# A change to a kernel

A Trainium2 kernel in raw Bass. Each change is traced through the code before it is run; then its result is given, and at the end why.

## The inputs

From the reference program:

~~~python
kernel_name = 'mk_gnn_ffn_d2_gnn_r8_1ed52c'
~~~

The reference program's inputs, by name, type and shape:

~~~text
x: float32 [6250, 256]
src: int32 [106250]
dst: int32 [106250]
edge_weight: float32 [106250]
L0_gnn_W6: float32 [256, 256]
L0_gnn_b6: float32 [256]
L0_gnn_W7: float32 [256, 256]
L0_gnn_b7: float32 [256]
L0_gnn_Wp: float32 [256, 256]
L0_gnn_bp: float32 [256]
L0_ffn_Wr: float32 [256, 8]
L0_ffn_br: float32 [8]
L0_ffn_W1: float32 [8, 256, 512]
L0_ffn_b1: float32 [8, 512]
L0_ffn_W2: float32 [8, 512, 256]
L0_ffn_b2: float32 [8, 256]
L0_ffn_gamma: float32 [256]
L0_ffn_beta: float32 [256]
L1_gnn_W1: float32 [256, 256]
L1_gnn_b1: float32 [256]
L1_gnn_W2: float32 [256, 256]
L1_gnn_b2: float32 [256]
L1_ffn_gate_w: float32 [256, 8]
L1_ffn_gate_b: float32 [8]
L1_ffn_w1: float32 [8, 256, 1024]
L1_ffn_b1: float32 [8, 1024]
L1_ffn_w2: float32 [8, 1024, 256]
L1_ffn_b2: float32 [8, 256]
~~~

## The kernel

This version passes the check below. Parts that the changes do not touch are left out, as marked.

~~~python
import concourse.bass as bass
from concourse import mybir
from contextlib import ExitStack
N = 6250
D = 256
NE = 106250
P = 128
NT = -(-N // P)
NP = NT * P
LAST = N - (NT - 1) * P
U = 7
NI = NT // U
KC = D // P
ROW1 = D + 4
Q = 4
RS_ = 8
BG = 16
NB = -(-NE // (P * P))
NC = -(-(-(-NE // P)) // (BG * Q)) * BG * Q
NGR = NC // Q
GI = NGR // BG
AHEAD = 4
W = 64
NPW = NP + W
HB = 4
NG = -(-NE // (P * P)) * P // Q
BK = 4
EC = NB * P
# ... lines 29 to 31 left out
CAP = -(-(5 * N) // (4 * E1))
RB = -(-CAP // P)
LASTR = CAP - (RB - 1) * P
HALF = (CAP + 1) // 2
DUMP = E1 * CAP
CLEAR = -(-DUMP // (16 * P))
GT = U * P
EPS_LN = 1e-5
EPS_DEG = 1e-12
class Count:
    def __init__(self, sem, base=0):
        self.sem, self.base, self.k, self.i, self.per = sem, base, 0, None, 0
    def tell(self, ins, n=1):
        ins.then_inc(self.sem, n)
        self.k += n
        return ins
    def now(self, back=0):
        v = self.base + self.k - back
        return v if self.i is None else v + self.per * self.i
    def enter(self, i, per):
        self.base += self.k
        self.k, self.i, self.per = 0, i, per
    def check(self):
        assert self.k == self.per, (self.k, self.per)
    def leave(self, trips):
        self.base += self.per * trips
        self.k, self.i = 0, None
def gnn_ffn(nc, x, src, dst, edge_weight, W6, b6, W7, b7, Wp, bp, Wr, br, W1a, b1a, W2a, b2a, gamma, beta,
            G1, g1, G2, g2, gate_w, gate_b, w1, b1, w2, b2, out):
    f32, i32, u32, i16, bf16 = (mybir.dt.float32, mybir.dt.int32, mybir.dt.uint32, mybir.dt.int16, mybir.dt.bfloat16)
    ALU, ACT, AX, ENG = mybir.AluOpType, mybir.ActivationFunctionType, mybir.AxisListType, mybir.EngineType
    def ts(t, w):
        return bass.ds(t * w, w)
    def a_node(t):
        return t.with_bounds(min_val=0, max_val=N)
    tab1 = nc.dram_tensor("tab1", [NP, ROW1], f32).ap()
    tab2 = nc.dram_tensor("tab2", [NP, D], f32).ap()
    tab3 = nc.dram_tensor("tab3", [NP, D], f32).ap()
    tab4 = nc.dram_tensor("tab4", [NP, D], f32).ap()
    slots_x = nc.dram_tensor("slots_x", [DUMP + NP, D], f32).ap()
    slots_y = nc.dram_tensor("slots_y", [DUMP, D], f32).ap()
    meta_d = nc.dram_tensor("meta_d", [2, EC], f32).ap()
    tab1_v = tab1.rearrange("(t p) d -> p t d", p=P)
    ctx = ExitStack()
    with ctx:
        def sb(name, shape, dt=f32):
            return ctx.enter_context(nc.sbuf_tensor(name, shape, dt))
        def sem(name):
            return ctx.enter_context(nc.semaphore(name))
        X = sb("X", [P, NT * D])
        ACC = sb("ACC", [P, KC * NPW])
        WORK = sb("WORK", [P, 14912])
        SRC = sb("SRC", [P, EC], i32)
        DST = sb("DST", [P, EC])
        EW = sb("EW", [P, EC])
        NRM = sb("NRM", [P, EC])
        XIN = sb("XIN", [P, U * D])
        XT = sb("XT", [P, U * D])
        WA = sb("WA", [P, KC * D])
        WB = sb("WB", [P, KC * D])
        WC = sb("WC", [P, KC * D])
        BA = sb("BA", [P, D])
        BB = sb("BB", [P, D])
        BC = sb("BC", [P, D])
        GAM = sb("GAM", [P, D])
        BET = sb("BET", [P, D])
        IDN = sb("IDN", [P, P])
        ONE = sb("ONE", [P, P])
        TRI = sb("TRI", [P, P])
        BASE = sb("BASE", [1, NG], i32)
        EXTRA = sb("EXTRA", [1, NG], i32)
        EXF = sb("EXF", [1, NG])
        IOTA = sb("IOTA", [P, P], i16)
        VALID = sb("VALID", [P, NT])
        MV = sb("MV", [P, NT * 2])
        RS = sb("RS", [P, NT])
        SD = sb("SD", [P, NT])
        DEGI = sb("DEGI", [P, NT])
        DINV = sb("DINV", [P, NT])
        DOX = sb("DOX", [P, NT * 4])
# ... lines 112 to 115 left out
        SSQ = sb("SSQ", [P, NT])
        NRV = sb("NRV", [P, NT])
        IDS = sb("IDS", [P, NT], i32)
        IDY = sb("IDY", [P, NT], i32)
        DIE = sb("DIE", [P, 4 * Q])
        DIX = sb("DIX", [P, Q])
        DRX = sb("DRX", [P, Q])
        PRD = sb("PRD", [P, 4 * Q])
        DRT = sb("DRT", [P, 4 * Q])
        DRI = sb("DRI", [P, 4 * Q])
        B7C = sb("B7C", [P, KC])
        RSD = sb("RSD", [P, NT])
        OPR = sb("OPR", [P, NT])
        NMR = sb("NMR", [P, NT])
        EPSL = sb("EPSL", [P, 1])
        EPSD = sb("EPSD", [P, 1])
        ZERO = sb("ZERO", [P, 1])
        SM = sb("SM", [1, 128])
        EXI = sb("EXI", [1, 4], i32)
        WAB = sb("WAB", [P, 2])
        MNT = sb("MNT", [P, KC])
        WRS = sb("WRS", [P, KC * E0])
        GWS = sb("GWS", [P, KC * E1])
        CNT = sb("CNT", [P, NT])
        GBS = sb("GBS", [P, E1])
        B1S = sb("B1S", [P, 2 * FC0])
        B1L = sb("B1L", [P, E1 * FC1])
        PSA = ctx.enter_context(nc.psum_tensor("PSA", [P, 8 * 512], f32))
        PS = [PSA[:, b * 512:(b + 1) * 512] for b in range(8)]
        def slot_t(u):
            return PS[u % BK][:, 0:D]
        def slot_o(u):
            return PS[BK + u % BK][:, 0:D]
        def gap(u):
            return BK if u >= BK else U - last_use(u) + u
        def last_use(u):
            return max(v for v in range(U) if v % BK == u % BK)
        at = [0]
        def carve(n):
            at[0] += n
            return ACC[:, at[0] - n:at[0]]
        E_SRC, E_DST = carve(EC).bitcast(i32), carve(EC).bitcast(i32)
        E_W, E_SF, E_DF = carve(EC), carve(EC), carve(EC)
        TEMP, TEMP_I = carve(2 * NB), carve(2 * NB).bitcast(i32)
        S_HI, S_LO, D_HI, D_LO = (carve(EC // 2).bitcast(i16) for _ in range(4))
        T_I = carve(EC).bitcast(i32)
        W_1, W_2, W_3 = E_W, E_SF, E_DF
        NH = 8 * NT
        DLO, HI = carve(HB * Q * P // 2).bitcast(bf16), carve(HB * Q * NH // 2).bitcast(bf16)
        SLO = XIN[:, 0:HB * Q * P // 2].bitcast(bf16)
        HT = XIN[:, 1024:1024 + 6 * NT]
        assert at[0] <= KC * NPW
        ROWS = [WORK[:, j * ROW1:(j + 1) * ROW1] for j in range(RS_ * Q)]
        DEGO = WORK[:, 0:RS_ * Q * ROW1].rearrange("p (j w) -> p j w", w=ROW1)
        DIB = WORK[:, RS_ * Q * ROW1:RS_ * Q * ROW1 + NPW]
        DIB_END = DIB[:, NP:NPW]
        ZB = WORK[:, 14912 - D:14912]
        ZB16 = ZB.bitcast(bf16)
        ROWDG = [WORK[:, 4096:4608], WORK[:, 4608:5120]]
        assert RS_ * Q * ROW1 + NPW <= 14912 - D
        SUMS = ACC[:, :].rearrange("p (c n) -> p c n", c=KC)
        SEL = [XIN[:, k * Q * W:(k + 1) * Q * W] for k in range(7)] + [XT[:, 0:Q * W]]
        SELX, SELD, DEGS = (XT[:, k * Q * W:(k + 1) * Q * W] for k in (1, 2, 3))
        META = XT[:, :]
        GMIN, GMAX = XIN[:, 0:NG], XIN[:, NG:2 * NG]
        TT = WORK[:, 0:2 * U * D]
        TU = WORK[:, 2 * U * D:3 * U * D]
        H7T = [WORK[:, 5376 + k * KC * GT:5376 + (k + 1) * KC * GT] for k in range(2)]
        HID = [XIN, XT]
# ... lines 185 to 189 left out
        YT = ACC[:, 512:512 + U * D]
        YN = ACC[:, 2560:2560 + U * D]
        H1 = WORK[:, 0:FC1 * CAP]
        XT1 = WORK[:, 7824:7824 + KC * CAP]
        YS = WORK[:, 9780:9780 + 2 * RB * D]
        W1L = ACC[:, 0:2 * KC * F1]
        W2L = ACC[:, 4096:4096 + 2 * FC1 * D]
        RBF = ACC[:, 8192:8192 + 2 * RB * D]
        B2L = [GAM, BET]
        YV = WORK[:, 0:U * D]
        YC = WORK[:, U * D:2 * U * D]
        YE = WORK[:, 2 * U * D:3 * U * D]
        YM = WORK[:, 3 * U * D:4 * U * D].bitcast(i32)
        NX = NT * E1
        LG, TA, OH, CU, TO, PA, PB_, E8, E8I = (WORK[:, k * NX:(k + 1) * NX] for k in range(9))
        MX, SE, PRB, IXF, POS, KEP, SLT, DMP, NIDI, NID = (WORK[:, 9 * NX + k * 64:9 * NX + k * 64 + NT]
                                                          for k in range(10))
        SCL = NRM[:, 0:NT]
# ... lines 208 to 214 left out
        s_diag, s_dib, s_dibd = sem("diagonals_ready"), sem("degree_rows_summed"), sem("degree_rows_ready")
        s_dost, s_accz, s_zf = sem("degree_column_stored"), sem("sums_cleared"), sem("slots_cleared")
        s_var, s_std = sem("variances_ready"), sem("deviations_ready")
        s_xin, s_xtp, s_xt = sem("tile_in"), sem("tile_transposed"), sem("transposed_tile_copied")
        s_mm, s_od, s_stg = sem("product_ready"), sem("product_taken"), sem("tile_stored")
        s_st = [sem(f"stores_of_batch_{k}") for k in range(2)]
        s_put = sem("tile_staged")
# ... lines 222 to 229 left out
        s_u2, s_a2 = sem("second_product"), sem("second_product_biased")
        s_u3, s_h7, s_d3, s_a3 = sem("third_up"), sem("third_hidden"), sem("third_product"), sem("third_added")
        s_xn, s_xb = sem("node_sums_begun"), sem("node_sums_biased")
        s_u5, s_a5, s_u6, s_a6 = sem("fifth_product"), sem("fifth_taken"), sem("sixth_product"), sem("sixth_added")
        s_nrv = sem("length_scales_ready")
        s_mean, s_rl, s_e1, s_x1 = sem("mean_ready"), sem("route_logits"), sem("exp_input"), sem("exp_done")
        s_ex, s_wab, s_wabp = sem("experts_chosen"), sem("expert_weights_row"), sem("expert_weights_spread")
        s_fw, s_fws = sem("chosen_experts_loaded"), sem("chosen_experts_scaled")
        s_up, s_hid = sem("up_product"), sem("hidden_ready")
# ... lines 239 to 253 left out
        s_dv = sem("vector_steps")
        dve = Count(s_dv)
        block = ctx.enter_context(nc.Block())
        RT, FA, SG = range(3)
        seq_in = {k: NT * n for n, k in enumerate([RT, FA, SG])}
        seq_xt = {k: NT * n for n, k in enumerate([FA, SG])}
        seq_mm = {FA: 0}
        TAB1, TAB2, TAB3, TAB4 = range(4)
        NU = 2 * FC0 * 2
        NU1 = FC1 * 2
        PARTS = ((0, RB - 1, P), (RB - 1, RB, LASTR))
        ND = -(-NT // 4)
        def per_tile(v, width):
            return v.rearrange("p (t a) -> p t a", a=1).to_broadcast([P, NT, width])
        def by_expert(v):
            return v.rearrange("p (t e) -> p t e", e=E1)
        def by_block(v):
            return v.rearrange("p (c n) -> p c n", c=KC)
        def stage(t):
            s = t % (2 * U)
            return TT[:, s * D:(s + 1) * D]
        def slot_8(t):
            return PS[t % 8][:, 0:D]
        def node_tile(t, c):
            return ACC[:, c * NPW + t * P:c * NPW + (t + 1) * P]
        @block.sync
        def _(sp):
# ... lines 281 to 313 left out
            def store_table(k, tab):
                for i in range(NI):
                    b = i % 2
                    for u in range(U):
                        t = U * i + u
                        sp.wait_ge(s_put, NT * k + t + 1)
                        sp.dma_start(tab[t * P:(t + 1) * P, 0:D], stage(t)).then_inc(s_st[b], 16)
                    if i:
                        sp.wait_ge(s_st[1 - b], 16 * U * ((4, 3)[1 - b] * k + (i - 1) // 2 + 1))
                        sp.sem_inc(s_stg, U)
                sp.wait_ge(s_st[0], 16 * U * 4 * (k + 1))
                sp.sem_inc(s_stg, U)
# ... lines 326 to 360 left out
            def store_y(e):
                k = e % 2
                sp.wait_ge(s_1y, RB * (e + 1))
                for r0, r1, rows in PARTS:
                    sp.dma_start(slots_y[e * CAP + r0 * P:e * CAP + (r1 - 1) * P + rows, :]
                                 .rearrange("(r p) d -> p r d", p=rows),
                                 YS[0:rows, (k * RB + r0) * D:(k * RB + r1) * D].rearrange("p (r d) -> p r d", d=D))\
                        .then_inc(s_ys[k], 16)
            def load_expert(e):
                k = e % 2
                sp.dma_start(W1L[:, k * KC * F1:(k + 1) * KC * F1].rearrange("p (k f) -> p k f", k=KC),
                             w1[e].rearrange("(k p) f -> p k f", p=P)).then_inc(s_lw[k], 16)
                sp.dma_start(W2L[:, k * FC1 * D:(k + 1) * FC1 * D].rearrange("p (k f) -> p k f", k=FC1),
                             w2[e].rearrange("(k p) f -> p k f", p=P)).then_inc(s_lw[k], 16)
                sp.dma_start(B2L[k][:, :], b2[e:e + 1, :].to_broadcast([P, D])).then_inc(s_lw[k], 16)
# ... lines 376 to 391 left out
            for g in range(NI):
                sp.wait_ge(s_fin, g + 1)
                tiles = min(U, NT - 1 - U * g)
                sp.dma_start(out[U * g * P:(U * g + tiles) * P, :].rearrange("(t p) d -> p t d", p=P),
                             X[:, U * g * D:(U * g + tiles) * D].rearrange("p (t d) -> p t d", d=D)).then_inc(s_out, 16)
            sp.dma_start(out[(NT - 1) * P:N, :], X[0:LAST, (NT - 1) * D:NT * D]).then_inc(s_out, 16)
            sp.wait_ge(s_out, 16 * (NI + 1))
        @block.gpsimd
        def _(po):
# ... lines 401 to 412 left out
            def gather_edges(layer, tab, width):
                for g in range(NGR):
                    n = NGR * layer + g
                    if n >= RS_:
                        po.wait_ge(s_free, 4 + n - RS_ + 1)
                    for k in range(Q):
                        c = Q * g + k
                        po.indirect_dma_start(
                            out=ROWS[c % (RS_ * Q)][:, 0:width], out_offset=None, in_=tab[:, :],
                            in_offset=bass.IndirectOffsetOnAxis(ap=SRC[:, c:c + 1].bitcast(u32), axis=0))\
                            .then_inc(s_row[g % RS_], 16)
            def table_stored(k):
                po.wait_ge(s_stg, NT * (k + 1))
            def clear_behind(products, k):
                for i in range(NI):
                    po.wait_ge(products, U * (i + 1))
                    end = GT * (i + 1) if i < NI - 1 else NPW
                    po.memset(SUMS[:, :, GT * i:end], 0.0).then_inc(s_accz, 1)
            with po.Fori(0, NC // (HB * Q)) as i:
                for h in range(HB):
# ... lines 433 to 439 left out
            po.wait_ge(s_histd, 1)
            po.memset(ACC[:, :], 0.0).then_inc(s_accz, 1)
            table_stored(TAB1)
            po.wait_ge(s_dost, 16)
            po.wait_ge(s_dibd, ND)
            gather_edges(0, tab1, ROW1)
            clear_behind(s_u2, 1)
            table_stored(TAB2)
            gather_edges(1, tab2, D)
            po.wait_ge(s_od, U + seq_mm[FA] + NT)
            po.wait_ge(s_var, 3)
            po.memset(ACC[:, :], 0.0).then_inc(s_accz, 1)
            table_stored(TAB3)
            gather_edges(2, tab3, D)
            clear_behind(s_u5, 3)
            table_stored(TAB4)
            gather_edges(3, tab4, D)
            po.wait_ge(s_wfree, 1)
            po.iota(NIDI.bitcast(i32), pattern=[[P, NT]], base=0, channel_multiplier=1).then_inc(s_nid, 1)
            po.iota(E8I.bitcast(i32), pattern=[[0, NT], [1, E1]], base=0, channel_multiplier=0).then_inc(s_nid, 1)
# ... lines 460 to 475 left out
        def _(pe):
# ... lines 477 to 486 left out
            def transpose_tile(k, i, u):
                n, m = seq_in[k] + U * i + u, seq_xt[k] + U * i + u
                pe.wait_ge(s_xin, n + 1)
                pe.wait_ge(s_xt, U + m + 1 - gap(u))
                for c in range(KC):
                    last = pe.transpose(slot_t(u)[:, c * P:(c + 1) * P], XIN[:, u * D + c * P:u * D + (c + 1) * P],
                                        IDN[:, :])
                last.then_inc(s_xtp, 1)
            pe.wait_ge(s_es, 1)
            pe.wait_ge(s_w, 48)
            HSRC, HDST = PS[0][:, 0:3 * NT], PS[1][:, 0:4 * NT]
# ... lines 498 to 512 left out
            for g in range(ND):
                w = P * min(4, NT - 4 * g)
                pe.wait_ge(s_diag, g + 1)
                if g >= 2:
                    pe.wait_ge(s_dibd, g - 1)
                pe.matmul(PS[2 + g % 2][:, 0:w], ONE[:, :], ROWDG[g % 2][:, 0:w], start=True, stop=True)\
                    .then_inc(s_dib, 1)
            more = pe.alloc_register("more_windows")
            pe.reg_mov(more, 1)
            def sum_edges(layer):
                with pe.Fori(0, GI) as i:
                    for k in range(BG):
                        g, q, h = BG * i + k, k % RS_, k % 4
                        def product(chosen):
                            for j in range(Q):
                                rows = ROWS[q * Q + j]
                                for c in range(KC):
                                    last = pe.matmul(PS[KC * h + c][:, 0:W], rows[:, c * P:(c + 1) * P],
                                                     chosen[:, j * W:(j + 1) * W], start=(j == 0), stop=(j == Q - 1))
                            return last
                        _, (extra,) = nc.values_load_multi_w_load_instructions(
                            EXTRA[0:1, bass.ds(g, 1)], engines=(ENG.PE,), min_val=0, max_val=NP // W,
                            skip_runtime_bounds_check_because="a count of windows of nodes")
                        pe.wait_ge(s_free, NGR * layer + g + 1)
                        pe.wait_ge(s_row[q], 16 * Q * (NGR // RS_ * layer + BG // RS_ * i + k // RS_ + 1))
                        if layer < 2:
                            pe.wait_ge(s_scl, NGR * layer + g + 1)
                        else:
                            pe.wait_ge(s_sel, (NGR + AHEAD) * (layer - 1) + g + 1)
                        product(SEL[q]).then_inc(s_p, 1)
                        with pe.If(extra > 0):
                            with pe.Fori(0, extra):
                                pe.wait_ge(s_mx, pe.snap(more))
                                product(SELX).then_inc(s_pe, 1)
                                pe.reg_add(more, more, 1)
                            pe.nop()
                pe.wait_ge(s_free, 4 + NGR * (layer + 1))
            def tile_products(w, used, taken):
                for t in range(NT):
                    if t >= 8:
                        pe.wait_ge(taken, t - 8 + 1)
                    for c in range(KC):
                        last = pe.matmul(slot_8(t), node_tile(t, c), w[:, c * D:(c + 1) * D],
                                         start=(c == 0), stop=(c == KC - 1))
                    last.then_inc(used, 1)
            pe.wait_ge(s_span, 1)
            sum_edges(0)
            tile_products(WA, s_u2, s_a2)
            pe.wait_ge(s_a2, NT)
            sum_edges(1)
            def third_up(i):
                for n in range(4 * i, 4 * i + 4):
                    hf, fo = n // 2 % 2, n % 2
                    if n >= 4:
                        pe.wait_ge(s_h7, n - 3)
                    at_n = GT * i + hf * (GT // 2)
                    for c in range(KC):
                        last = pe.matmul(PS[n % 4][:, 0:GT // 2], WB[:, c * D + fo * P:c * D + (fo + 1) * P],
                                         SUMS[:, c:c + 1, at_n:at_n + GT // 2].rearrange("p c n -> p (c n)"),
                                         start=(c == 0), stop=(c == KC - 1))
                    last.then_inc(s_u3, 1)
            def third_down(i):
                pe.wait_ge(s_h7, 4 * (i + 1))
                for u in range(U):
                    t = U * i + u
                    if t >= BK:
                        pe.wait_ge(s_a3, t - BK + 1)
                    for c in range(KC):
                        last = pe.matmul(slot_o(t), H7T[i % 2][:, c * GT + u * P:c * GT + (u + 1) * P],
                                         WC[:, c * D:(c + 1) * D], start=(c == 0), stop=(c == KC - 1))
                    last.then_inc(s_d3, 1)
# ... lines 584 to 607 left out
            with pe.Fori(0, NI) as i:
                pe.wait_ge(s_hid, NU * i + NU)
                for u in range(U):
                    transpose_tile(FA, i, u)
                pe.wait_ge(s_xt, U + seq_xt[FA] + U * i + U)
                for q in range(NU):
                    fe, hf = q // 2, q % 2
# ... lines 615 to 623 left out
                for u in range(U):
                    pe.wait_ge(s_od, U + seq_mm[FA] + U * i + u + 1 - gap(u))
                    for fe in range(2 * FC0):
                        last = pe.matmul(slot_o(u), H0[:, fe * GT + u * P:fe * GT + (u + 1) * P],
                                         W2S[:, fe * D:(fe + 1) * D], start=(fe == 0), stop=(fe == 2 * FC0 - 1))
                    last.then_inc(s_mm, 1)
            pe.wait_ge(s_od, U + seq_mm[FA] + NT)
            sum_edges(2)
            pe.wait_ge(s_w2, 64)
            tile_products(WA, s_u5, s_a5)
            pe.wait_ge(s_a5, NT)
            sum_edges(3)
            tile_products(WB, s_u6, s_a6)
            pe.wait_ge(s_a6, NT)
            pe.sem_inc(s_gate, U)
            with pe.Fori(0, NI) as i:
# ... lines 640 to 651 left out
            for e in range(E1):
# ... lines 653 to 656 left out
                for r in range(RB):
                    rows = min(P, CAP - r * P)
                    if r >= BK:
                        pe.wait_ge(s_1x, RB * e + r - BK + 1)
                    for c in range(KC):
                        last = pe.transpose(PS[r % BK][:, c * P:c * P + rows],
# ... lines 663 to 677 left out
                for r in range(RB):
                    rows = min(P, CAP - r * P)
                    if e or r >= BK:
                        pe.wait_ge(s_1y, RB * e + r - BK + 1)
                    for f in range(FC1):
                        last = pe.matmul(PS[BK + r % BK][0:rows, 0:D],
# ... lines 684 to 688 left out
        def _(ac):
            ac.sem_inc(s_xt, U)
            def deviation(n):
                ac.wait_ge(s_var, n)
                ac.activation(SD[:, :].rearrange("p (t a) -> p t a", a=1),
                              MV[:, :].rearrange("p (t c) -> p t c", c=2)[:, :, 1:2],
                              ACT.Sqrt, bias=EPSL[:, :]).then_inc(s_std, 1)
            def copy_transposed(k, i, func, into):
                for u in range(U):
                    ac.wait_ge(s_xtp, U + seq_in[k] + U * i + u + 1)
                    if k == SG:
                        ac.wait_ge(s_gate, U * i + u + 1)
                    ac.activation(into(u), by_block(slot_t(u)), func).then_inc(s_xt, 1)
            def to_slot(u):
                return by_block(XT[:, u * D:(u + 1) * D])
# ... lines 704 to 720 left out
            def roots(g, k):
                h = slice(Q * (k % 4), Q * (k % 4 + 1))
                ac.wait_ge(s_prd, g + 1)
                ac.activation(DRT[:, h], PRD[:, h], ACT.Sqrt, bias=EPSD[:, :]).then_inc(s_dr, 1)
            def scale_selection(layer, g, k):
                if layer:
                    ac.wait_ge(s_sel, g + 1)
                else:
                    ac.wait_ge(s_nm, g + 1)
                for j in range(Q):
                    part = SEL[k % RS_][:, j * W:(j + 1) * W]
                    last = ac.activation(part, part, ACT.Copy, scale=NRM[:, bass.ds(Q * g + j, 1)])
                last.then_inc(s_scl, 1)
# ... lines 734 to 747 left out
            for t in range(NT):
                i = t // U
                ac.wait_ge(s_a2, t + 1)
                if i >= 2:
                    ac.wait_ge(s_stg, NT * TAB2 + U * (i - 1))
                ac.activation(stage(t), TU[:, t % U * D:(t % U + 1) * D], ACT.Relu).then_inc(s_put, 1)
            with ac.Fori(0, GI) as i:
                for k in range(BG):
# ... lines 756 to 771 left out
            def to_block(u):
                return by_block(XT0)[:, :, u * P:(u + 1) * P]
            def gelus(i):
                for q in range(NU):
                    fe, hf = q // 2, q % 2
                    ac.wait_ge(s_up, NU * i + q + 1)
                    ac.activation(H0[:, fe * GT + hf * (GT // 2):fe * GT + (hf + 1) * (GT // 2)],
                                  PS[q % 4][:, 0:GT // 2], ACT.Gelu, bias=B1S[:, fe:fe + 1]).then_inc(s_hid, 1)
            def deviation_of_7(n):
                ac.wait_ge(s_v7, n)
                ac.activation(NR7[:, :].rearrange("p (u a) -> p u a", a=1),
                              MV7[:, :].rearrange("p (u c) -> p u c", c=2)[:, :, 1:2],
                              ACT.Sqrt, bias=EPSL[:, :]).then_inc(s_d7, 1)
# ... lines 785 to 790 left out
                deviation_of_7(i)
            deviation_of_7(NI)
            deviation(3)
            for t in range(NT):
                ac.wait_ge(s_xn, t + 1)
                x_t = X[:, t * D:(t + 1) * D]
                ac.activation(x_t, x_t, ACT.Identity, bias=NMR[:, t:t + 1]).then_inc(s_xb, 1)
            def lengths(i):
                ac.wait_ge(s_sq, i + 1)
                ac.activation(NRV[:, U * i:U * (i + 1)], SSQ[:, U * i:U * (i + 1)], ACT.Sqrt).then_inc(s_nr, 1)
            def stage_scaled(i):
                ac.wait_ge(s_nrv, i + 1)
                for u in range(U):
                    t = U * i + u
                    if i >= 2 and u == 0:
                        ac.wait_ge(s_stg, NT * TAB4 + U * (i - 1))
                    ac.activation(stage(t), HID[i % 2][:, u * D:(u + 1) * D], ACT.Copy, scale=NRV[:, t:t + 1])\
                        .then_inc(s_put, 1)
            lengths(0)
            for i in range(NI):
                if i + 1 < NI:
                    lengths(i + 1)
                stage_scaled(i)
            deviation(4)
            with ac.Fori(0, NI) as i:
                copy_transposed(SG, i, ACT.Copy, to_slot)
            ac.wait_ge(s_ei, 1)
# ... lines 818 to 838 left out
        def _(ve):
            def settle():
                ve.wait_ge(s_dv, dve.now())
            def hold(semaphore, value):
                ve.wait_ge(semaphore, value)
                ve.sem_inc(s_vtick, 1)
            step = dve.tell
            def loop(start, trips, per, body):
                with ve.Fori(start, trips) as i:
                    dve.enter(i - start if start else i, per)
                    body(i)
                    dve.check()
                dve.leave(trips - start)
            def tile(v, i, u):
                return v[:, ts(U * i + u, D)]
            def slot(v, u):
                return v[:, u * D:(u + 1) * D]
            def normalized(into, i, u):
                t = U * i + u
                return ve.tensor_scalar(into, tile(X, i, u), MV[:, bass.ds(2 * t, 1)], RS[:, bass.ds(t, 1)],
                                        ALU.subtract, ALU.mult)
            def moments(i):
                hold(s_dv, dve.now())
                for u in range(U):
                    last = ve.bn_stats(ST7[:, u * 6:(u + 1) * 6], tile(X, i, u))
                step(last)
                hold(s_dv, dve.now())
                for u in range(U):
                    last = ve.bn_aggr(MV7[:, 2 * u:2 * u + 2], ST7[:, u * 6:(u + 1) * 6])
                step(last)
                settle()
                step(ve.tensor_copy(MV[:, ts(i, 2 * U)], MV7[:, :]))
            def reciprocal_deviation(n):
                settle()
                ve.sem_inc(s_var, 1)
                ve.wait_ge(s_std, n)
                step(ve.reciprocal(RS[:, :], SD[:, :]))
                settle()
            def feed(k, i, make):
                for u in range(U):
                    ve.wait_ge(s_xtp, seq_in[k] + U * i + u + 1)
                    make(slot(XIN, u), i, u).then_inc(s_xin, 1)
            def feed_normalized(k, i):
                feed(k, i, normalized)
            def fed(k, i, consume):
                with_next = i is not None
                return with_next
# ... lines 886 to 943 left out
            def bits(into, values, width, i, h):
                ins = ve.tensor_tensor(
                    into, IOTA[:, 0:width].rearrange("p (a n) -> p a n", a=1).to_broadcast([P, Q, width]),
                    values[:, bass.ds(HB * Q * i + Q * h, Q)].rearrange("p (j a) -> p j a", a=1)
                    .to_broadcast([P, Q, width]), ALU.is_equal)
                return ins
            def onehots(i):
                for h in range(HB):
                    lows, highs = slice(h * Q * P, (h + 1) * Q * P), slice(h * Q * NH, (h + 1) * Q * NH)
                    hi = HI[:, highs].rearrange("p (j m) -> p j m", m=NH)
                    ve.wait_ge(s_hist, HB * i + h + 1)
                    bits(hi[:, :, 0:NT], D_HI, NT, i, h)
                    bits(hi[:, :, 7 * NT:8 * NT], S_HI, NT, i, h)
                    bits(SLO[:, lows].rearrange("p (j n) -> p j n", n=P), S_LO, P, i, h)
                    bits(DLO[:, lows].rearrange("p (j n) -> p j n", n=P), D_LO, P, i, h).then_inc(s_hot, 1)
# ... lines 959 to 1005 left out
            def load_window(g, k):
                for into, row_of, most in ((base_of, BASE, N), (extra_of, EXTRA, NP // W)):
                    ve.reg_mov(into[k % RS_], nc.values_load_multi_w_load_instructions(
                        row_of[0:1, bass.ds(g, 1)], engines=(ENG.DVE,), min_val=0, max_val=most,
                        skip_runtime_bounds_check_because="nodes and windows of nodes")[1][0])
            def edges(v, g):
                return v[:, bass.ds(Q * g, Q)]
            def quad(v, k):
                return v[:, Q * (k % 4):Q * (k % 4 + 1)]
            def by_edge(v):
                return v.rearrange("p (j a) -> p j a", a=1)
            def by_window(v):
                return v.rearrange("p (j n) -> p j n", n=W)
            def select(into, places):
                return ve.tensor_tensor(
                    by_window(into), IOTA[:, 0:W].rearrange("p (a n) -> p a n", a=1).to_broadcast([P, Q, W]),
                    by_edge(places).to_broadcast([P, Q, W]), ALU.is_equal)
            def degrees_of(into, chosen, first):
                return ve.tensor_tensor(
                    by_window(into), by_window(chosen),
                    DIB[:, bass.ds(first, W)].rearrange("p (a n) -> p a n", a=1).to_broadcast([P, Q, W]), ALU.mult)
            def sum_of(into, weighted):
                return ve.tensor_reduce(into, by_window(weighted), AX.X, ALU.add)
            def add_sums(k, first):
                both = SUMS[:, :, bass.ds(first, W)]
                two = PSA[:, KC * (k % 4) * 512:KC * (k % 4 + 1) * 512].rearrange("p (c n) -> p c n", c=KC)
                return ve.tensor_tensor(both, both, two[:, :, 0:W], ALU.add)
            def chained(ins):
                ins.then_inc(s_vx, 1)
                ve.reg_add(zx, zx, 1)
                hold(s_vx, ve.snap(zx))
            def next_window(e, k):
                chained(ve.tensor_scalar(DRX[:, :], DRX[:, :], float(W), None, ALU.subtract))
                return a_node(ve.snap(base_of[k % RS_]) + W * e + W)
            def further_degrees(g, k):
                extra = ve.snap(extra_of[k % RS_])
                with ve.If(extra > 0):
                    hold(s_dv, dve.now())
                    chained(ve.tensor_copy(DRX[:, :], edges(DST, g)))
                    with ve.Fori(0, extra) as e:
                        first = next_window(e, k)
                        chained(select(SELD, DRX[:, :]))
                        chained(degrees_of(DEGS, SELD, first))
                        chained(sum_of(DIX[:, :], DEGS))
                        chained(ve.tensor_tensor(quad(DIE, k), quad(DIE, k), DIX[:, :], ALU.add))
                    hold(s_vx, ve.snap(zx))
            def further_sums(layer, g, k):
                extra = ve.snap(extra_of[k % RS_])
                with ve.If(extra > 0):
                    hold(s_dv, dve.now())
                    chained(ve.tensor_copy(DRX[:, :], edges(DST, g)))
                    with ve.Fori(0, extra) as e:
                        first = next_window(e, k)
                        chained(select(SELX, DRX[:, :]))
                        if layer < 2:
                            chained(ve.tensor_tensor(by_window(SELX), by_window(SELX),
                                                     by_edge(edges(NRM, g)).to_broadcast([P, Q, W]), ALU.mult))
                        ve.sem_inc(s_mx, 1)
                        hold(s_pe, ve.snap(z))
                        ve.reg_add(z, z, 1)
                        chained(add_sums(k, first))
                    hold(s_vx, ve.snap(zx))
            def window_of(k):
                return a_node(ve.snap(base_of[k % RS_]))
            def sum_weighted():
                for k in range(AHEAD):
                    load_window(k, k)
                    step(select(SEL[k], edges(DST, k)))
                    settle()
                    step(degrees_of(DEGS, SEL[k], window_of(k)))
                    settle()
                    step(sum_of(quad(DIE, k), DEGS))
                    further_degrees(k, k)
                def multiply_degrees(g, k, uses):
                    q = k % RS_
                    ve.wait_ge(s_row[q], 16 * Q * uses)
                    ve.tensor_tensor(by_edge(quad(PRD, k)), by_edge(quad(DIE, k)),
                                     DEGO[:, q * Q:(q + 1) * Q, D:D + 1], ALU.mult).then_inc(s_prd, 1)
                def invert(g, k):
                    ve.wait_ge(s_dr, g + 1)
                    step(ve.reciprocal(quad(DRI, k), quad(DRT, k)))
                def weigh(g, k):
                    ve.tensor_tensor(edges(NRM, g), quad(DRI, k), edges(EW, g), ALU.mult).then_inc(s_nm, 1)
                settle()
                for k in range(3):
                    multiply_degrees(k, k, 1)
                for k in range(2):
                    invert(k, k)
                settle()
                for k in range(2):
                    weigh(k, k)
                def groups(i, last=False):
                    for k in range(BG):
                        g = BG * i + k
                        left = BG - k if last else BG
                        if left > 3:
                            multiply_degrees(g + 3, k + 3, BG // RS_ * i + (k + 3) // RS_ + 1)
                        if left > 2:
                            invert(g + 2, k + 2)
                        if left > AHEAD:
                            load_window(g + AHEAD, k + AHEAD)
                            step(select(SEL[(k + AHEAD) % RS_], edges(DST, g + AHEAD)))
                        if left > 2:
                            settle()
                            weigh(g + 2, k + 2)
                        if left > AHEAD:
                            step(degrees_of(DEGS, SEL[(k + AHEAD) % RS_], window_of(k + AHEAD)))
                        ve.wait_ge(s_p, g + 1)
                        step(add_sums(k, window_of(k)))
                        settle()
                        if left > AHEAD:
                            step(sum_of(quad(DIE, k + AHEAD), DEGS))
                        further_sums(0, g, k)
                        ve.sem_inc(s_free, 1)
                        if left > AHEAD:
                            further_degrees(g + AHEAD, k + AHEAD)
                            settle()
                loop(0, GI - 1, 5 * BG, groups)
                groups(GI - 1, last=True)
            def sum_edges(layer):
                for k in range(AHEAD):
                    load_window(k, k)
                    select(SEL[k], edges(DST, k)).then_inc(s_sel, 1)
                def groups(i):
                    for k in range(BG):
                        g = BG * i + k
                        ve.wait_ge(s_p, NGR * layer + g + 1)
                        step(add_sums(k, window_of(k)))
                        load_window(g + AHEAD, k + AHEAD)
                        settle()
                        further_sums(layer, g, k)
                        ve.sem_inc(s_free, 1)
                        select(SEL[(k + AHEAD) % RS_], edges(DST, g + AHEAD)).then_inc(s_sel, 1)
                loop(0, GI, BG, groups)
                ve.wait_ge(s_sel, (NGR + AHEAD) * layer)
            ve.wait_ge(s_accz, 1)
            sum_weighted()
            ve.wait_ge(s_par, 144)
            for t in range(NT):
                ve.wait_ge(s_u2, t + 1)
                if t >= U:
                    ve.wait_ge(s_put, NT * TAB2 + t - U + 1)
                ve.tensor_tensor(TU[:, t % U * D:(t % U + 1) * D], slot_8(t), BA[:, :], ALU.add).then_inc(s_a2, 1)
                x_t = X[:, t * D:(t + 1) * D]
                last = ve.tensor_tensor(x_t, x_t, BC[:, :], ALU.add)
            step(last)
            ve.wait_ge(s_accz, 1 + NI)
            sum_edges(1)
            def ahead(k, make, take, per):
                feed(k, 0, make)
                def body(i):
                    feed(k, i + 1, make)
                    take(i)
                loop(0, NI - 1, per, body)
                take(NI - 1)
# ... lines 1161 to 1175 left out
            def row(a, w=1):
                return SM[0:1, a:a + w]
            def softmax(logits, exps, probs, top, neg, total, turn):
                step(ve.tensor_reduce(row(top), logits, AX.X, ALU.max))
                settle()
                ve.tensor_scalar(row(neg), row(top), -1.0, None, ALU.mult).then_inc(s_e1, 1)
                ve.wait_ge(s_x1, turn)
                step(ve.tensor_reduce(row(total), exps, AX.X, ALU.add))
                settle()
                step(ve.reciprocal(row(total), row(total)))
                settle()
                step(ve.tensor_scalar(probs, exps, row(total), None, ALU.mult))
                settle()
# ... lines 1189 to 1235 left out
            def take_ffn(i):
                for u in range(U):
                    ve.wait_ge(s_mm, U + seq_mm[FA] + U * i + u + 1)
                    ve.tensor_tensor(slot(YT, u), slot_o(u), BC[:, :], ALU.add).then_inc(s_od, 1)
                    last = normalized(slot(YN, u), i, u)
                step(last)
# ... lines 1242 to 1277 left out
            for t in range(NT):
                if t >= 2 * U and t % U == 0:
                    ve.wait_ge(s_stg, NT * TAB3 + t - U)
                x_t = X[:, t * D:(t + 1) * D]
                ve.tensor_scalar(stage(t), x_t, MV[:, 2 * t:2 * t + 1], RSD[:, t:t + 1], ALU.subtract, ALU.mult)\
                    .then_inc(s_put, 1)
                ve.scalar_tensor_tensor(x_t, x_t, OPR[:, t:t + 1], BB[:, :], ALU.mult, ALU.add).then_inc(s_xn, 1)
            ve.wait_ge(s_accz, 2 + NI)
            sum_edges(2)
            def hidden(i):
                for u in range(U):
                    t = U * i + u
                    ve.wait_ge(s_u5, t + 1)
                    ve.scalar_tensor_tensor(slot(HID[i % 2], u), slot_8(t), DINV[:, t:t + 1], BA[:, :],
                                            ALU.mult, ALU.add).then_inc(s_a5, 1)
            def squares(i):
                ve.wait_ge(s_a5, U * (i + 1))
                for u in range(U):
                    t = U * i + u
                    last = ve.scalar_tensor_tensor(slot(TU, u), slot(HID[i % 2], u), 1.0, slot(HID[i % 2], u),
                                                   ALU.mult, ALU.mult, accum_out=SSQ[:, t:t + 1])
                last.then_inc(s_sq, 1)
            def length_scales(i):
                ve.wait_ge(s_nr, i + 1)
                nr = NRV[:, U * i:U * (i + 1)]
                step(ve.tensor_scalar(nr, nr, 1e-12, None, ALU.max))
                settle()
                step(ve.reciprocal(nr, nr))
                settle()
                ve.tensor_tensor(nr, nr, DINV[:, U * i:U * (i + 1)], ALU.mult).then_inc(s_nrv, 1)
            hidden(0)
            squares(0)
            for i in range(NI):
                if i + 1 < NI:
                    if i >= 1:
                        ve.wait_ge(s_put, NT * TAB4 + U * i)
                    hidden(i + 1)
                    squares(i + 1)
                length_scales(i)
            ve.wait_ge(s_accz, 2 + 2 * NI)
            ve.wait_ge(s_put, NT * (TAB4 + 1))
            sum_edges(3)
            ve.wait_ge(s_xb, NT)
            for i in range(NI):
                for t in range(U * i, U * (i + 1)):
                    ve.wait_ge(s_u6, t + 1)
                    x_t = X[:, t * D:(t + 1) * D]
                    ve.scalar_tensor_tensor(x_t, slot_8(t), DINV[:, t:t + 1], x_t, ALU.mult, ALU.add)\
                        .then_inc(s_a6, 1)
                ve.wait_ge(s_a6, U * (i + 1))
                moments(i)
            reciprocal_deviation(4)
# ... lines 1330 to 1427 left out
_INS = ['x', 'src', 'dst', 'edge_weight', 'L0_gnn_W6', 'L0_gnn_b6', 'L0_gnn_W7', 'L0_gnn_b7', 'L0_gnn_Wp', 'L0_gnn_bp',
# ... lines 1429 to 1431 left out
def kernel(**inputs):
# ... lines 1433 to 1438 left out
    for name in _INS:
        a = _np.ascontiguousarray(inputs[name])
        arrays[f"in_{name}"] = a
        args.append(nc.dram_tensor(f"in_{name}", a.shape, _mybir.dt.from_np(a.dtype), kind="ExternalInput").ap())
    args.append(nc.dram_tensor("out_x", (N, D), _mybir.dt.float32, kind="ExternalOutput").ap())
# ... lines 1444 to 1447 left out
~~~

## The check

Each version is built for the chip and then run in the instruction-level simulator with its race detector on. The run must end, and the outputs must be finite and agree with the reference within bounds. A version can fail by a data race, a semaphore race, a deadlock, NaN or inf, wrong values, a read of memory that it has not written, or a refusal by the build. The simulator fills memory that was never written with NaN and refuses most reads of bytes that still belong to an earlier tile. The race detector takes semaphore waits and drains, with what follows from them, as order. Queue order serves between TensorE's matmuls and transposes, except in the row-tile case below; on another engine it does not order a compute instruction's write after an earlier compute instruction's read, whatever the distance. It also counts as data races, when nothing orders them, two engines on one PSUM bank and 32-partition quadrant, reads included; two matmuls from different row tiles of one tiling mode into one bank and quadrant; and two Pool instructions in which different Q7 cores both read or both write the same 16 partitions, the cores being counted from each operand's start partition. A wait on an engine's compute instruction covers its earlier compute instructions. Most reads of SBUF or PSUM bytes last written under another tensor's name are refused, padding included.

## Change 1, to the kernel above

~~~diff
--- before.py
+++ after.py
@@ -232,6 +232,7 @@
         s_xn, s_xb = sem("node_sums_begun"), sem("node_sums_biased")
         s_u5, s_a5, s_u6, s_a6 = sem("fifth_product"), sem("fifth_taken"), sem("sixth_product"), sem("sixth_added")
         s_nrv = sem("length_scales_ready")
+        s_tr, s_tc = sem("own_rows_transposed"), sem("own_rows_in_sums")
         s_mean, s_rl, s_e1, s_x1 = sem("mean_ready"), sem("route_logits"), sem("exp_input"), sem("exp_done")
         s_ex, s_wab, s_wabp = sem("experts_chosen"), sem("expert_weights_row"), sem("expert_weights_spread")
         s_fw, s_fws = sem("chosen_experts_loaded"), sem("chosen_experts_scaled")
@@ -272,6 +273,10 @@
         def stage(t):
             s = t % (2 * U)
             return TT[:, s * D:(s + 1) * D]
+        def slot_l(t):
+            return PS[t % BK][:, 0:D]
+        def own(j):
+            return PSA[:, (4 + KC * (j % 2)) * 512:(4 + KC * (j % 2 + 1)) * 512]
         def slot_8(t):
             return PS[t % 8][:, 0:D]
         def node_tile(t, c):
@@ -446,13 +451,11 @@
             clear_behind(s_u2, 1)
             table_stored(TAB2)
             gather_edges(1, tab2, D)
-            po.wait_ge(s_od, U + seq_mm[FA] + NT)
-            po.wait_ge(s_var, 3)
-            po.memset(ACC[:, :], 0.0).then_inc(s_accz, 1)
             table_stored(TAB3)
+            po.wait_ge(s_tr, NT)
             gather_edges(2, tab3, D)
-            clear_behind(s_u5, 3)
             table_stored(TAB4)
+            po.wait_ge(s_tr, 2 * NT)
             gather_edges(3, tab4, D)
             po.wait_ge(s_wfree, 1)
             po.iota(NIDI.bitcast(i32), pattern=[[P, NT]], base=0, channel_multiplier=1).then_inc(s_nid, 1)
@@ -547,17 +550,26 @@
                                 pe.reg_add(more, more, 1)
                             pe.nop()
                 pe.wait_ge(s_free, 4 + NGR * (layer + 1))
-            def tile_products(w, used, taken):
-                for t in range(NT):
-                    if t >= 8:
-                        pe.wait_ge(taken, t - 8 + 1)
+            def tile_products(tiles, w, slot, slots, used, taken):
+                for t in tiles:
+                    if t >= slots:
+                        pe.wait_ge(taken, t - slots + 1)
                     for c in range(KC):
-                        last = pe.matmul(slot_8(t), node_tile(t, c), w[:, c * D:(c + 1) * D],
+                        last = pe.matmul(slot(t), node_tile(t, c), w[:, c * D:(c + 1) * D],
                                          start=(c == 0), stop=(c == KC - 1))
                     last.then_inc(used, 1)
+            def own_rows(tiles, k, n):
+                for t in tiles:
+                    pe.wait_ge(s_put, NT * k + t + 1)
+                    if t % 4 == 0 and t >= 8:
+                        pe.wait_ge(s_tc, ND * n + t // 4 - 1)
+                    for c in range(KC):
+                        last = pe.transpose(own(t // 4)[:, c * 512 + t % 4 * P:c * 512 + (t % 4 + 1) * P],
+                                            stage(t)[:, c * P:(c + 1) * P], IDN[:, :])
+                    last.then_inc(s_tr, 1)
             pe.wait_ge(s_span, 1)
             sum_edges(0)
-            tile_products(WA, s_u2, s_a2)
+            tile_products(range(NT), WA, slot_8, 8, s_u2, s_a2)
             pe.wait_ge(s_a2, NT)
             sum_edges(1)
             def third_up(i):
@@ -628,12 +640,19 @@
                                          W2S[:, fe * D:(fe + 1) * D], start=(fe == 0), stop=(fe == 2 * FC0 - 1))
                     last.then_inc(s_mm, 1)
             pe.wait_ge(s_od, U + seq_mm[FA] + NT)
+            own_rows(range(NT), TAB3, 0)
+            pe.wait_ge(s_tc, ND)
             sum_edges(2)
             pe.wait_ge(s_w2, 64)
-            tile_products(WA, s_u5, s_a5)
+            tile_products(range(2 * U), WA, slot_l, BK, s_u5, s_a5)
+            for i in range(NI):
+                own_rows(range(U * i, U * (i + 1)), TAB4, 1)
+                if i + 2 < NI:
+                    tile_products(range(U * (i + 2), U * (i + 3)), WA, slot_l, BK, s_u5, s_a5)
             pe.wait_ge(s_a5, NT)
+            pe.wait_ge(s_tc, 2 * ND)
             sum_edges(3)
-            tile_products(WB, s_u6, s_a6)
+            tile_products(range(NT), WB, slot_8, 8, s_u6, s_a6)
             pe.wait_ge(s_a6, NT)
             pe.sem_inc(s_gate, U)
             with pe.Fori(0, NI) as i:
@@ -791,10 +810,17 @@
                 deviation_of_7(i)
             deviation_of_7(NI)
             deviation(3)
+            def own_sums(t, n):
+                if t % 4 == 3 or t == NT - 1:
+                    j, w = t // 4, (t % 4 + 1) * P
+                    ac.wait_ge(s_tr, NT * n + t + 1)
+                    ac.activation(SUMS[:, :, j * 512:j * 512 + w], by_block(own(j))[:, :, 0:w], ACT.Copy)\
+                        .then_inc(s_tc, 1)
             for t in range(NT):
                 ac.wait_ge(s_xn, t + 1)
                 x_t = X[:, t * D:(t + 1) * D]
                 ac.activation(x_t, x_t, ACT.Identity, bias=NMR[:, t:t + 1]).then_inc(s_xb, 1)
+                own_sums(t, 0)
             def lengths(i):
                 ac.wait_ge(s_sq, i + 1)
                 ac.activation(NRV[:, U * i:U * (i + 1)], SSQ[:, U * i:U * (i + 1)], ACT.Sqrt).then_inc(s_nr, 1)
@@ -804,6 +830,7 @@
                     t = U * i + u
                     if i >= 2 and u == 0:
                         ac.wait_ge(s_stg, NT * TAB4 + U * (i - 1))
+                        ac.wait_ge(s_tr, NT + U * (i - 1))
                     ac.activation(stage(t), HID[i % 2][:, u * D:(u + 1) * D], ACT.Copy, scale=NRV[:, t:t + 1])\
                         .then_inc(s_put, 1)
             lengths(0)
@@ -811,6 +838,11 @@
                 if i + 1 < NI:
                     lengths(i + 1)
                 stage_scaled(i)
+                if i:
+                    for t in range(U * (i - 1), U * i):
+                        own_sums(t, 1)
+            for t in range(U * (NI - 1), NT):
+                own_sums(t, 1)
             deviation(4)
             with ac.Fori(0, NI) as i:
                 copy_transposed(SG, i, ACT.Copy, to_slot)
@@ -1278,17 +1310,18 @@
             for t in range(NT):
                 if t >= 2 * U and t % U == 0:
                     ve.wait_ge(s_stg, NT * TAB3 + t - U)
+                    ve.wait_ge(s_tr, t - U)
                 x_t = X[:, t * D:(t + 1) * D]
                 ve.tensor_scalar(stage(t), x_t, MV[:, 2 * t:2 * t + 1], RSD[:, t:t + 1], ALU.subtract, ALU.mult)\
                     .then_inc(s_put, 1)
                 ve.scalar_tensor_tensor(x_t, x_t, OPR[:, t:t + 1], BB[:, :], ALU.mult, ALU.add).then_inc(s_xn, 1)
-            ve.wait_ge(s_accz, 2 + NI)
+            ve.wait_ge(s_tc, ND)
             sum_edges(2)
             def hidden(i):
                 for u in range(U):
                     t = U * i + u
                     ve.wait_ge(s_u5, t + 1)
-                    ve.scalar_tensor_tensor(slot(HID[i % 2], u), slot_8(t), DINV[:, t:t + 1], BA[:, :],
+                    ve.scalar_tensor_tensor(slot(HID[i % 2], u), slot_l(t), DINV[:, t:t + 1], BA[:, :],
                                             ALU.mult, ALU.add).then_inc(s_a5, 1)
             def squares(i):
                 ve.wait_ge(s_a5, U * (i + 1))
@@ -1314,7 +1347,7 @@
                     hidden(i + 1)
                     squares(i + 1)
                 length_scales(i)
-            ve.wait_ge(s_accz, 2 + 2 * NI)
+            ve.wait_ge(s_tc, 2 * ND)
             ve.wait_ge(s_put, NT * (TAB4 + 1))
             sum_edges(3)
             ve.wait_ge(s_xb, NT)
~~~

### Trace

1. Hunks in order.
- Semaphores `s_tr` and `s_tc` are added.
- Helpers: `slot_l(t)` is bank t % 4. `own(j)` is banks 4-5 for even j and 6-7 for odd j.
- Pool: both later clears of ACC go, with their `s_od`, `s_var` and `s_u5` waits. Gathers 2 and 3 gain `s_tr` waits of 49 and 98.
- TensorE: `tile_products` takes a tile range and a slot function. `own_rows` transposes staged tiles into `own(t // 4)`. The third-table use runs whole, the fourth is interleaved with products.
- ScalarE: `own_sums` copies four tiles at a time from `own(j)` into SUMS and raises `s_tc`. `stage_scaled` gains an `s_tr` wait.
- VectorE: staging gains an `s_tr` wait, `hidden` reads `slot_l`, and two `s_accz` waits become `s_tc` waits of ND and 2·ND.

2. Constants. NT = 49, U = 7, NI = 7, KC = 2, BK = 4, ND = 13, NP = 6272, NPW = 6336. `own_sums` fires at t = 3, 7, ..., 47 and at 48, so 12 + 1 = 13 increments per use, which equals ND.

3. Are the new operands legal? `pe.transpose` reads fp32 SBUF (stage tile, identity) and writes fp32 PSUM at c·512 + (t % 4)·128, inside one bank. The ScalarE copy reads a 2 × 512 view of two banks and writes SBUF fp32. For j = 12, w = 128 and 12·512 + 128 = 6272, in bounds. All legal.

4. Third table, PSUM. Are banks 4-7 free when `own_rows(range(NT), TAB3, 0)` begins? They held `slot_o` of the feed-forward part. `pe.wait_ge(s_od, U + seq_mm[FA] + NT)` stands directly before, so VectorE has taken every product. Reuse: t = 8 waits for `s_tc` ≥ 1 (j = 0 copied), t = 12 for ≥ 2, t = 48 for ≥ 11. Each is the copy two groups back, in the same bank pair. Closed by that wait.

5. Third table, ACC. The removed Pool memset waited for `s_od` and `s_var`. `own_sums(t, 0)` writes ACC after `s_tr`; that follows an `s_put` from VectorE, issued behind its earlier reads of YT and YN, and TensorE transposes behind its H0 matmuls. A wait on an engine's compute instruction covers its earlier compute instructions. take_ffn is partly left out, but these waits hold the order for what is printed.

6. Third table, progress. ScalarE at t = 3 needs `s_xn` ≥ 4 and `s_tr` ≥ 4; TensorE needs only `s_put` for t < 8. TensorE at t = 12 needs the j = 1 copy, which ScalarE makes at t = 7 with `s_tr` ≥ 8, already supplied by tiles 0 to 7. VectorE at t = 14 needs `s_tr` ≥ 7 and the stores. No cycle here. At the end `s_tc` = 13 and `s_tr` = 49.

7. Stage buffers and gathers. Slot reuse at t = 14 is guarded by `ve.wait_ge(s_tr, t - U)` = 7, covering tiles 0 to 6, with `s_stg` covering the stores. Gather 2 writes ROWS over TT only after `po.wait_ge(s_tr, NT)`. This closes. `sum_edges(2)` on TensorE and VectorE waits for `s_tc` ≥ 13, so the banks and SUMS are ready.

8. Tail columns 6272 to 6335 of each SUMS block are no longer cleared. `add_sums` may touch them, but `node_tile` ends at 6272, so nothing consumes those sums.

9. Fourth table, order per engine, since three engines now depend on one another.
TensorE: `tile_products(range(2 * U), ...)` gives tiles 0-13; then i = 0: `own_rows` 0-6, products 14-20; i = 1: `own_rows` 7-13, products 21-27; and so on.
VectorE: `hidden(0)`, then i = 0: `hidden(1)`, scales 0; i = 1: `hidden(2)`, scales 1; i = 2: `hidden(3)`, `squares(3)`, scales 2.
ScalarE: `lengths(0)`; i = 0: `lengths(1)`, stage 0; i = 1: `lengths(2)`, stage 1, `own_sums` for tiles 0-6; i = 2: `lengths(3)`, stage 2, `own_sums` for tiles 7-13.

10. Running it. Tiles 0-13 flow through four banks as `s_a5` rises. Stage 0 raises `s_put` to 154, so `own_rows` 0-6 runs; t = 4 uses banks 6-7 and has no wait. Products 14-20 follow, `hidden(2)` and `squares(2)` raise `s_sq` to 3, `lengths(2)` passes, scales 1 come, and stage 1 raises `s_put` for tiles 7-13. ScalarE then runs `own_sums` for 0-6: only t = 3 fires, so `s_tc` becomes 14.

11. Can TensorE finish `own_rows` 7-13? t = 7 passes. t = 8 needs 13·1 + 8 // 4 - 1 = 14, which is there. t = 12 needs 13 + 3 - 1 = 15, meaning the copy of j = 1. That copy is tied to `t % 4 == 3` at t = 7, and t = 7 is in ScalarE's batch `range(U * (i - 1), U * i)` of i = 2.

12. What must ScalarE pass first at i = 2? `lengths(i + 1)` is `lengths(3)`, with `ac.wait_ge(s_sq, i + 1)` = 4. The fourth `s_sq` comes from `squares(3)`, which needs `s_a5` ≥ 28, so `hidden(3)` and `s_u5` ≥ 22 to 28. Product 21 stands on TensorE after `own_rows` 7-13, thus behind the wait at t = 12.

13. The cycle: TensorE at t = 12 waits for `s_tc` 15; ScalarE waits for `s_sq` 4 before it can give it; VectorE waits for `s_u5` 22; TensorE gives that only after t = 12. Could another increment break it? `s_tc` is raised only in `own_sums`, and its 13 earlier increments are all in the base. `s_sq` is raised once per `squares` call. Neither queue can step past its own wait, so the stop is certain on every schedule.

14. Other places. At that point gather 3 is still held by `s_tr` ≥ 98. Bank use is disjoint: `slot_l` 0-3, `own` 4-7. SUMS tiles 0-3 are overwritten after their product reads, since `s_tr` covers earlier TensorE work. No race is found before the stop. A value question remains: own rows now seed sums that used to start from zero, with no printed edge list or scale altered, so the result would also be likely to differ; it lies after the stop.

15. Weighing. The third-table use runs through in order. The fourth-table interleave closes a three-engine cycle at tile 12, before any output is written. The forecast is a hang, ahead of the probable wrong sums.

Verdict before the run: it deadlocks (chance of passing: 3 in 100).

### Result

The version deadlocked.

~~~text
DeadlockException: Deadlock detected!
simulate(): machine quiescent with 53 timeline(s) still parked — deadlock:
  core 0 I-15364: parked on SemWait { wait: SyncWait { sync_type: semaphore, id: 170, ant_name: Some("own_rows_in_sums"), wait_mode: sem_ge_imm, wait_value: Some(15), wait_reg: None }, receive_overhead_ns: 29 }
  core 0 I-19627: parked on SemWait { wait: SyncWait { sync_type: semaphore, id: 185, ant_name: Some("squares_ready"), wait_mode: sem_ge_imm, wait_value: Some(4), wait_reg: None }, receive_overhead_ns: 8 }
[cut]
~~~

## Trying a fix

Steps 11 to 13 found it: the first printed park, `own_rows_in_sums` at 15, is TensorE at tile 12; the second, `squares_ready` at 4, is ScalarE in `lengths(3)`. The repair must issue each copy before ScalarE asks for later squares, so each batch is copied right after its own staging.

~~~diff
--- before.py
+++ after.py
@@ -839,9 +839,6 @@
                     lengths(i + 1)
                 stage_scaled(i)
-                if i:
-                    for t in range(U * (i - 1), U * i):
-                        own_sums(t, 1)
-            for t in range(U * (NI - 1), NT):
-                own_sums(t, 1)
+                for t in range(U * i, U * (i + 1)):
+                    own_sums(t, 1)
             deviation(4)
             with ac.Fori(0, NI) as i:
~~~

The copy at tile 7 now follows stage 1 and precedes `lengths(3)`. It needs only `s_tr` 57, which TensorE supplies before tile 12; later batches order likewise, and 13 copies remain. Each copy still follows the products of its tiles. The main risk is values: own rows seed sums that formerly began at zero, while the printed edge passes are unchanged. Only loose bounds or an input convention could absorb that. Chance of passing: 50 in 100.

The patched version passed the check.

The run confirms that the cycle is gone and that the results stay within the bounds; it was not run on a chip. The patch cures the fault and keeps the own rows, giving up the one-batch lag of the copies. "The repair must issue each copy before ScalarE asks for later squares" is too strong: `own_sums(11, 1)` could follow `lengths(3)`. Why the seeded sums pass is not shown.

## Why change 1 failed

The rule comes from the code: a wait that cannot be met without an increment standing behind a wait on its own consequence never ends. Before the change, Pool cleared the sums and the fourth-table products waited for no copy: once begun, their only wait was for `s_a5` from VectorE. A chip would hang too (not run); the Trainium skill's page on debugging hangs lists an unsatisfiable set of semaphore waits as a cause.

The trace in hindsight. The forecast of a hang was right, and steps 11 to 13 decided it.

Step 10, "t = 4 uses banks 6-7 and has no wait", is false: t = 4 waits for `s_put` 147 + 5 = 152; only the `s_tc` wait is absent.

Step 14, "gather 3 is still held by `s_tr` ≥ 98", is false: Pool stops earlier, at `table_stored(TAB4)`, with `s_stg` due at 196.

Step 15's "probable wrong sums" is not borne out: the patched version keeps every `own_sums` call and its outputs agree within the bounds. Whether they differ at all from those of the kernel before the change, as step 14 thinks likely, the run does not show; the edge preparation is not printed.

Step 5 leans on left-out lines for H0 and take_ffn.

To carry over. When a change interleaves engines in batches, and copies lag a batch behind a wait for later work, run the batch where the reuse of a buffer pair waits for a lagging copy (here t = 12, banks 6-7) and follow each wait to the increment and the waits queued ahead of it.
